# A change to a kernel

A Trainium2 kernel in raw Bass. Each change is traced through the code before it is run; then its result is given, and at the end why.

## The inputs

From the reference program:

~~~python
kernel_name = 'mk_prb_d2_jaxref_r8_7497d0'
~~~

The reference program's inputs, by name, type and shape:

~~~text
L0_attn_x: float32 [1, 2048, 128]
L0_attn_wq: float32 [1024, 128]
L0_attn_w_kv_down: float32 [64, 128]
L0_attn_w_k_up: float32 [1024, 64]
L0_attn_w_v_up: float32 [1024, 64]
L0_attn_wo: float32 [128, 1024]
L0_ffn_weight: float32 [128, 128]
L0_ffn_ln_gamma: float32 [128]
L0_ffn_ln_beta: float32 [128]
L1_attn_q_weight: float32 [128, 16, 8]
L1_attn_v_weight: float32 [128, 16, 8]
L1_attn_out_w: float32 [128, 128]
L1_attn_out_b: float32 [128]
L1_ffn_cn_w1: float32 [128, 128]
L1_ffn_cn_b1: float32 [128]
L1_ffn_cn_w2: float32 [128, 64]
L1_ffn_cn_b2: float32 [64]
L1_ffn_cn_w3: float32 [64, 32]
L1_ffn_cn_b3: float32 [32]
L1_ffn_cn_w4: float32 [32, 1]
L1_ffn_cn_b4: float32 [1]
L1_ffn_gc_w1: float32 [128, 64]
L1_ffn_gc_b1: float32 [64]
L1_ffn_gc_w2: float32 [64, 32]
L1_ffn_gc_b2: float32 [32]
L1_ffn_gc_w3: float32 [32, 1]
L1_ffn_gc_b3: float32 [1]
L1_ffn_adaptive_range: float32 [1]
~~~

## The kernel

This version passes the check below. Parts that the changes do not touch are left out, as marked.

~~~python
from contextlib import ExitStack
import concourse.bass as bass
from concourse import mybir
F32 = mybir.dt.float32
BF16 = mybir.dt.bfloat16
F16 = mybir.dt.float16
I32 = mybir.dt.int32
ALU = mybir.AluOpType
ACT = mybir.ActivationFunctionType
AX = mybir.AxisListType
P = 128
S = 2048
D = 128
H = 16
HD = 64
L = 64
PAIRS = H // 2
CH = 512
NCH = S // CH
NT = S // P
UNITS = sum((4 * c + 4) // 2 for c in range(NCH))
LAG = 2
HIGH_LAG = 4
PBUF = 4
MSHIFT = 2048.0
NEG = -1.0e30
LN_EPS, FFN_EPS, EPS, QB = 1e-5, 1e-3, 1e-5, 128.0
UNIT = [(c, k) for c in range(NCH) for k in range(0, 4 * c + 4, 2)]
CHUNK_END = {u: c for u, (c, k) in enumerate(UNIT) if k == 4 * c + 2}
PIECES = [(t, k, min(CH, (t + 1) * P - k)) for t in range(NT) for k in range(0, (t + 1) * P, CH)]
MAXES = len(PIECES)
PER_SLOT = 2
AHEAD = 12
ROPES = 4 * NCH
ROPE_FIRST = 2
SLOTS = 2 * UNITS
CHUNK_MAXED = {max(p for p, (t, _, _) in enumerate(PIECES) if t // 4 == c): c for c in range(NCH)}
def works_of_slot(w, more):
    def pieces(w):
        e, p = divmod((w + AHEAD) * PER_SLOT, MAXES)
        return [(e, p + j) for j in range(PER_SLOT)] if e < 2 or more else []
    first, second, last = [], [], []
    for e, p in pieces(w - 1):
        if p in CHUNK_MAXED:
            first.append(("mrow", CHUNK_MAXED[p], e))
    for (e, p), place in zip(pieces(w), (first, second)):
        place.append(("max", p, e))
    if more and 0 <= w - ROPE_FIRST < ROPES:
        second.append(("rope", w - ROPE_FIRST, 2))
    for lag, kind in ((1, "sum"), (2, "out")):
        e, u = divmod(w - lag, UNITS)
        if e >= 0 and u in CHUNK_END:
            last.append((kind, CHUNK_END[u], e))
    if w == SLOTS - 1:
        last += [("sum", NCH - 1, 1), ("out", NCH - 1, 1)]
    return first, second, last
def plan(first, more):
    n, slots = first, []
    for w in range(SLOTS):
        places = []
        for place in works_of_slot(w, more):
            places.append([(*use, n + j) for j, use in enumerate(place)])
            n += len(place)
        slots.append(places)
    return slots, n
PROLOGUE = [("rope", r) for r in range(ROPES)]
for _p in range(AHEAD * PER_SLOT):
    PROLOGUE += [("max", _p)] + ([("mrow", CHUNK_MAXED[_p])] if _p in CHUNK_MAXED else [])
PROLOGUE.pop()
BODY, _end = plan(len(PROLOGUE), True)
PER_PAIR = _end - len(PROLOGUE)
assert PER_PAIR % 2 == 0
LAST, _ = plan(len(PROLOGUE), False)
def build(nc, x, wqT, wqpT, wkT, wkpT, wv, woT, mats, cols, rows, cosT, sinT, out):
    with ExitStack() as ctx:
        def sb(name, shape, dt=F32):
            return ctx.enter_context(nc.sbuf_tensor(name, shape, dt))
        def ps(name, shape):
            return ctx.enter_context(nc.psum_tensor(name, shape, F32))
        def sem(name):
            return ctx.enter_context(nc.semaphore(name))
        ST = ps("ST", [P, 2, 2, CH])
        WK = ps("WK", [P, 2, CH])
        OU = ps("OU", [P, CH])
        RS = ps("RS", [P, CH])
        X = sb("X", [P, NT, D])
        XN = sb("XN", [P, NT, D])
        ACC = sb("ACC", [P, NT, D])
        XNT = sb("XNT", [P, S])
        XH = sb("XH", [P, S], F16)
        XL = sb("XL", [P, S], F16)
        LT = sb("LT", [P, S], F16)
        LS = sb("LS", [P, NT, 2, L], F16)
        COS = sb("COS", [P, S])
        SIN = sb("SIN", [P, S])
        WQH = sb("WQH", [P, 2, H * HD], F16)
        WQL = sb("WQL", [P, 2, H * HD], F16)
        WKH = sb("WKH", [P, 2, H * HD], F16)
        WKL = sb("WKL", [P, 2, H * HD], F16)
        GG = sb("GG", [P, H * D])
        MA = sb("MA", [P, mats.shape[1]])
        CO = sb("CO", [P, cols.shape[1]])
        RW = sb("RW", [1, rows.shape[1]])
        QS = sb("QS", [P, 2, S], F16)
        QM = sb("QM", [HD + 1, 2, S], F16)
        KK = sb("KK", [P, 2, S], F16)
        KL = sb("KL", [HD + 1, 2, S], F16)
        SG = sb("SG", [P, 4, S], F16)
        RA = sb("RA", [P, 2, CH])
        RB = sb("RB", [P, 2, CH])
        PR = sb("PR", [P, PBUF, 2, CH])
        PL = sb("PL", [P, PBUF, 2, CH], F16)
        OS = sb("OS", [P, 2, CH])
        RSS = sb("RSS", [P, 2, CH])
        RL = sb("RL", [P, 2, 4])
        MP = sb("MP", [P, NT, 4])
        NM = sb("NM", [P, NT])
        MM = sb("MM", [P, 2, 4], F16)
        MT = sb("MT", [4, 2, P], F16)
        ST6 = sb("ST6", [P, NT, 6])
        MV = sb("MV", [P, NT, 2])
        SD = sb("SD", [P, NT])
        RD = sb("RD", [P, NT])
        AM = sb("AM", [P, 4])
        AMG = sb("AMG", [P, 4])
        EX = sb("EX", [P, 4])
        IV = sb("IV", [P, 4])
        SC = sb("SC", [P, 8])
        TC = sb("TC", [P, 16])
        ONE = sb("ONE", [P, 32], BF16)
        IDB = sb("IDB", [P, P], BF16)
        IDH = sb("IDH", [P, P], F16)
        MK = sb("MK", [P, 2, P], BF16)
        SEL = sb("SEL", [P, 1])
        EPSC = sb("EPSC", [P, 2])
        WT = sb("WT", [P, 2 * D])
        RAW = PR[:, :, :, :].rearrange("p b j n -> p (b j n)")
        WQ = RAW[:, 0:2 * H * HD].rearrange("p (a n) -> p a n", a=2)
        WKU = RAW[:, 2 * H * HD:4 * H * HD].rearrange("p (a n) -> p a n", a=2)
        WV = QS[0:HD, :, :].bitcast(F32).rearrange("p s n -> p (s n)").rearrange("p (h a l) -> p h a l", h=H, a=2)
        WO = KK[0:HD, :, :].bitcast(F32).rearrange("p s n -> p (s n)").rearrange("p (h m) -> p h m", h=H)
        Z = SG[:, 0:2, :].bitcast(F32).rearrange("p a n -> p (a n)").rearrange("p (t d) -> p t d", d=D)
        ZT = XNT
        PH = PR[:, :, :, :].bitcast(BF16).rearrange("p b j (n two) -> p b j n two", two=2)[:, :, :, :, 1]
        def mat(n, rows_=P, cols_=D):
            return MA[0:rows_, n * D:n * D + cols_]
# ... lines 147 to 154 left out
        xn_ready, xnt_ready = sem("xn_ready"), sem("xnt_ready")
        xt_copied = sem("xt_copied")
        split_ready, am_ready, amg_ready = sem("split_ready"), sem("am_ready"), sem("amg_ready")
        wd_ready = sem("wd_ready")
        latt_ready, latt_used = sem("latt_ready"), sem("latt_used")
        lats_ready, lats_used = sem("lats_ready"), sem("lats_used")
        gg_ready, gg_used = sem("gg_ready"), sem("gg_used")
        const_ready = sem("const_ready")
        z_ready, zt_ready, zt_copied = sem("z_ready"), sem("zt_ready"), sem("zt_copied")
        zmax_ready, zmaxg_ready, wf_ready = sem("zmax_ready"), sem("zmaxg_ready"), sem("wf_ready")
        ffn_ready = sem("ffn_ready")
        rope_ready, max_ready, mrow_ready = sem("rope_ready"), sem("max_ready"), sem("mrow_ready")
        sum_ready, out_ready = sem("sum_ready"), sem("out_ready")
        rope_copied, rope_product, rope_summed = sem("rope_copied"), sem("rope_product"), sem("rope_summed")
        high_ready, low_ready = sem("high_ready"), sem("low_ready")
        stacked = [sem("slot0_stacked"), sem("slot1_stacked")]
        piece_done, mneg_ready, mparts_ready = sem("piece_done"), sem("mneg_ready"), sem("mparts_ready")
        mt_copied, mrow_stacked = sem("mt_copied"), [sem("mrow_stacked0"), sem("mrow_stacked1")]
        scores_ready, probs_ready, low_probs = sem("scores_ready"), sem("probs_ready"), sem("low_probs")
        unit_summed, chunk_copied = sem("unit_summed"), sem("chunk_copied")
        rl_ready, acc_ready = sem("rl_ready"), sem("acc_ready")
        x1_stats, x1_std, x1n, x1t, x1t_copied = (sem("x1_stats"), sem("x1_std"), sem("x1n"), sem("x1t"),
                                                  sem("x1t_copied"))
        m1_ready, m1_copied = sem("m1_ready"), sem("m1_copied")
        gc_mm, gc_act, gc_done = sem("gc_mm"), sem("gc_act"), sem("gc_done")
        cn_mm, cn_act, cn_tw, cn_out = sem("cn_mm"), sem("cn_act"), sem("cn_twist"), sem("cn_out")
        y_ready, y_done, stored = sem("y_ready"), sem("y_done"), sem("stored")
        block = ctx.enter_context(nc.Block())
        def bank_of(n):
            return n % 2
        def bank_read(kind, a, e, i):
            if kind == "rope":
                return rope_copied, i * ROPES + a + 1
            if kind == "max":
                return piece_done, i * (2 * MAXES) + e * MAXES + a + 1
            chunks = i * (2 * NCH) + e * NCH + a
            if kind == "mrow":
                return mt_copied, chunks + 1
            return (rl_ready, chunks + 1) if kind == "sum" else (acc_ready, chunks + NCH + 1)
        @block.sync
        def _(sp):
            sp.dma_start(X[:, :, :], x.rearrange("(t p) d -> p t d", p=P)).then_inc(x_in, 16)
            sp.dma_start(MA[:, :], mats).then_inc(m_in, 16)
            sp.dma_start(CO[:, :], cols).then_inc(m_in, 16)
            sp.dma_start(RW[:, :], rows).then_inc(m_in, 16)
            sp.dma_start(WQ[:, 0, :], wqT).then_inc(w_in, 16)
            sp.dma_start(WQ[:, 1, :], wqpT).then_inc(w_in, 16)
            for half in range(2):
                sp.dma_start(WKU[half * L:half * L + L, 0, :], wkT).then_inc(w_in, 16)
                sp.dma_start(WKU[half * L:half * L + L, 1, :], wkpT).then_inc(w_in, 16)
            sp.dma_start(COS[:, :], cosT).then_inc(t_in, 16)
            sp.dma_start(SIN[:, :], sinT).then_inc(t_in, 16)
            for half in range(2):
                sp.dma_start(WV[:, :, half, :], wv.rearrange("(h d) l -> d h l", d=HD)).then_inc(g_in, 16)
            sp.dma_start(WO[:, :, :], woT.rearrange("(h d) m -> d h m", d=HD)).then_inc(g_in, 16)
            def stack(slot):
                q0 = slot * HD
                for dst, part in ((QS[0:HD, slot, :], 0), (QS[HD:P, slot, :], 1), (QM[0:HD, slot, :], 0),
                                  (KK[0:HD, slot, :], 2), (KK[HD:P, slot, :], 2), (KL[0:HD, slot, :], 3)):
                    sp.dma_start(dst, SG[q0:q0 + HD, part, :]).then_inc(stacked[slot], 16)
            def mrow(i, e, c):
                sp.wait_ge(mt_copied, i * (2 * NCH) + e * NCH + c + 1)
                sp.dma_start(QM[HD:HD + 1, e % 2, c * CH:(c + 1) * CH], MT[:, c % 2, :]).then_inc(mrow_stacked[c % 2], 16)
            sp.wait_ge(low_ready, 2 * NCH)
            sp.wait_ge(high_ready, 2 * NCH)
            stack(0)
            stack(1)
            mrow(0, 0, 0)
            mrow(0, 0, 1)
            def pair(i, more):
                for e, c in ((0, 2), (0, 3), (1, 0), (1, 1)):
                    mrow(i, e, c)
                if more:
                    sp.wait_ge(low_ready, i * (2 * NCH) + 4 * NCH)
                    sp.wait_ge(high_ready, i * (2 * NCH) + 4 * NCH)
                    sp.wait_ge(scores_ready, i * SLOTS + UNITS)
                    stack(0)
                for e, c in ((1, 2), (1, 3)) + (((2, 0), (2, 1)) if more else ()):
                    mrow(i, e, c)
                if more:
                    sp.wait_ge(scores_ready, i * SLOTS + SLOTS)
                    stack(1)
            with sp.Fori(0, PAIRS - 1) as i:
                pair(i, True)
            pair(PAIRS - 1, False)
            for c in range(NCH):
                sp.wait_ge(y_done, c + 1)
                sp.dma_start(out.rearrange("(t p) d -> p t d", p=P)[:, 4 * c:4 * c + 4, :],
                             X[:, 4 * c:4 * c + 4, :]).then_inc(stored, 16)
            sp.wait_ge(stored, 16 * NCH)
        @block.tensor
        def _(pe):
            def tile_T(src_tile, c, copied, n):
                bank = ST[:, c // 2, c % 2, :]
                for t in range(4):
                    mm = pe.transpose(bank[:, t * P:(t + 1) * P], src_tile(4 * c + t), mat(IDENT))
                mm.then_inc(n, 1)
            pe.wait_ge(m_in, 48)
            for c in range(NCH):
                pe.wait_ge(xn_ready, 4 * c + 4)
                tile_T(lambda t: XN[:, t, :], c, None, xnt_ready)
            pe.wait_ge(wd_ready, 1)
            for c in range(NCH):
                pe.wait_ge(xt_copied, c + 1)
                pe.wait_ge(split_ready, c + 1)
                pe.matmul(ST[:, c // 2, c % 2, :], WT[:, 0:P], XNT[:, c * CH:(c + 1) * CH],
                          start=True, stop=True).then_inc(latt_ready, 1)
            for g in range(2):
                for t in range(8):
                    mm = pe.matmul(WK[:, g, t * L:(t + 1) * L], XNT[:, (8 * g + t) * P:(8 * g + t + 1) * P],
                                   WT[:, 0:L], start=True, stop=True, skip_group_check=True)
                mm.then_inc(lats_ready, 1)
            pe.wait_ge(g_in, 48)
            for h in range(H):
                bank = (OU, RS)[h // 4 % 2]
                if h % 4 == 0 and h >= 8:
                    pe.wait_ge(gg_used, h // 4 - 1)
                mm = pe.matmul(bank[:, h % 4 * D:(h % 4 + 1) * D],
                               WV[:, h, :, :].rearrange("d a l -> d (a l)"), WO[:, h, :],
                               start=True, stop=True, skip_group_check=True)
                if h % 4 == 3:
                    mm.then_inc(gg_ready, 1)
            for c in range(NCH):
                pe.wait_ge(latt_used, c + 1)
                pe.wait_ge(z_ready, 4 * c + 4)
                tile_T(lambda t: Z[:, t, :], c, None, zt_ready)
            pe.wait_ge(wf_ready, 1)
            for c in range(NCH):
                pe.wait_ge(zt_copied, c + 1)
                for t in range(4):
                    mm = pe.matmul(ST[:, c // 2, c % 2, t * P:(t + 1) * P],
                                   ZT[:, (4 * c + t) * P:(4 * c + t + 1) * P], WT[:, P:2 * P],
                                   start=True, stop=True, skip_group_check=True)
                mm.then_inc(ffn_ready, 1)
            pe.wait_ge(acc_ready, NCH)
            pe.wait_ge(lats_used, 2)
            pe.wait_ge(gg_used, 4)
            pe.wait_ge(const_ready, 1)
            pe.sem_inc(unit_summed, PBUF)
            def rope(r, n, pair_):
                kind, c, swapped = r // (2 * NCH), r // 2 % NCH, r % 2
                bank = WK[:, bank_of(n), :]
                cs = slice(c * CH, (c + 1) * CH)
                def w(t):
                    return t[:, swapped, 0:P] if isinstance(pair_, int) and pair_ == 0 else t[:, swapped, bass.ds(pair_ * P, P)]
                if kind == 0:
                    pe.matmul(bank, w(WQH), XH[:, cs], start=True, stop=False)
                    pe.matmul(bank, w(WQH), XL[:, cs], start=False, stop=False)
                    mm = pe.matmul(bank, w(WQL), XH[:, cs], start=False, stop=True)
                else:
                    pe.matmul(bank, w(WKH), LT[:, cs], start=True, stop=False)
                    mm = pe.matmul(bank, w(WKL), LT[:, cs], start=False, stop=True)
                mm.then_inc(rope_ready, 1)
            def max_piece(p, n, slot):
                t, k, w = PIECES[p]
                bank = WK[:, bank_of(n), 0:w]
                diagonal = k + w == (t + 1) * P
                mm = pe.matmul(bank, QS[:, slot, t * P:(t + 1) * P], KK[:, slot, k:k + w],
                               start=True, stop=not diagonal)
                if diagonal:
                    mm = pe.matmul(WK[:, bank_of(n), w - P:w], IDB[:, :], MK[:, 0, :], start=False, stop=True)
                mm.then_inc(max_ready, 1)
            def mrow(c, n, chunks):
                pe.wait_ge(mparts_ready, chunks + 1)
                pe.transpose(WK[:, bank_of(n), :].bitcast(F16)[0:4, 0:P], MM[:, c % 2, :], IDH[:, :])\
                    .then_inc(mrow_ready, 1)
            def scores(g, j):
                slot, (c, k0) = g // UNITS % 2, UNIT[g % UNITS]
                for k in (k0 + j,):
                    n0 = max(0, k - 4 * c) * P
                    bank = ST[:, g % 2, j, n0:CH]
                    q = slice(c * CH + n0, (c + 1) * CH)
                    diagonal = k >= 4 * c
                    pe.matmul(bank, KK[:, slot, k * P:(k + 1) * P], QS[:, slot, q], start=True, stop=False)
                    mm = pe.matmul(bank, KL[:, slot, k * P:(k + 1) * P], QM[:, slot, q],
                                   start=False, stop=not diagonal)
                    if diagonal:
                        mm = pe.matmul(ST[:, g % 2, j, n0:n0 + P], IDB[:, :], MK[:, 1, :],
                                       start=False, stop=True)
                if j == 1:
                    mm.then_inc(scores_ready, 1)
            def values(g):
                c, k0 = UNIT[g % UNITS]
                b = g % PBUF
                n0 = [max(0, k0 + j - 4 * c) * P for j in range(2)]
                for j in range(2):
                    pe.matmul(OU[:, n0[j]:CH], LS[:, k0 + j, :, :].rearrange("p a l -> p (a l)"),
                              PH[:, b, j, n0[j]:CH], start=(k0 + j == 0), stop=False, skip_group_check=True)
                for j in range(2):
                    pe.matmul(OU[HD * j:HD * j + HD, n0[j]:CH], LS[:, k0 + j, 0, :], PL[:, b, j, n0[j]:CH],
                              start=False, stop=(k0 == 4 * c + 2), skip_group_check=True)
                for j in range(2):
                    row = 0 if c == 0 else 64 * j
                    for part, src in enumerate((PH, PL)):
                        mm = pe.matmul(RS[row + 32 * part:row + 32 * part + 32, n0[j]:CH], ONE[:, :],
                                       src[:, b, j, n0[j]:CH], start=(k0 == 0 and (j == 0 or c > 0)),
                                       stop=(k0 == 4 * c + 2), skip_group_check=True)
                mm.then_inc(unit_summed, 1)
            def sums(e, c, n):
                rows_ = HD if c == 0 else P
                for t in range(4):
                    mm = pe.matmul(WK[:, bank_of(n), t:t + 1], RSS[0:rows_, c % 2, t * P:(t + 1) * P],
                                   SEL[0:rows_, :], start=True, stop=True, skip_group_check=True)
                mm.then_inc(sum_ready, 1)
            def outs(e, c, n, i):
                g = (GG[:, bass.ds(i * (2 * D) + e * D, D)] if not isinstance(i, int)
                     else GG[:, (2 * i + e) * D:(2 * i + e + 1) * D])
                for t in range(4):
                    mm = pe.matmul(WK[:, bank_of(n), t * P:(t + 1) * P], OS[:, c % 2, t * P:(t + 1) * P], g,
                                   start=True, stop=True, skip_group_check=True)
                mm.then_inc(out_ready, 1)
            def pair(i, slots, more):
                units = i * SLOTS
                used = []
                def work(kind, a, e, n):
                    if len(used) < 2:
                        pe.wait_ge(acc_ready, i * (2 * NCH) + NCH)
                        pe.wait_ge(piece_done, i * (2 * MAXES) + AHEAD * PER_SLOT)
                    else:
                        pe.wait_ge(*bank_read(*used[-2], i))
                    used.append((kind, a, e))
                    if kind == "rope":
                        rope(a, n, i + 1)
                    elif kind == "mrow":
                        mrow(a, n, i * (2 * NCH) + e * NCH + a)
                    elif kind == "max":
                        if a == 0:
                            pe.wait_ge(stacked[e % 2], i * 96 + 96 * (e // 2 + 1))
                        max_piece(a, n, e % 2)
                    else:
                        pe.wait_ge(chunk_copied, i * (2 * NCH) + e * NCH + a + 1)
                        if kind == "sum":
                            sums(e, a, n)
                        else:
                            outs(e, a, n, i)
                for w, (first, second, last) in enumerate(slots):
                    e = w // UNITS
                    g = w + LAG
                    made = g < SLOTS or more
                    for use in first:
                        work(*use)
                    if made:
                        c, k0 = UNIT[g % UNITS]
                        if k0 == 0:
                            pe.wait_ge(mrow_stacked[c % 2], i * 64 + 32 * (g // UNITS) + 16 * (c // 2) + 16)
                        pe.wait_ge(probs_ready, units + g - 1)
                        scores(g, 0)
                    for use in second:
                        work(*use)
                    if made:
                        scores(g, 1)
                    c, k0 = UNIT[w % UNITS]
                    if w == 0:
                        pe.wait_ge(acc_ready, i * (2 * NCH) + NCH)
                    elif k0 == 0:
                        pe.wait_ge(chunk_copied, i * (2 * NCH) + e * NCH + c)
                    pe.wait_ge(low_probs, units + w + 1)
                    values(w)
                    for use in last:
                        work(*use)
            for n, (kind, a) in enumerate(PROLOGUE):
                if n >= 2:
                    was, b = PROLOGUE[n - 2]
                    pe.wait_ge({"rope": rope_product, "max": piece_done, "mrow": mt_copied}[was], b + 1)
                if kind == "rope":
                    rope(a, n, 0)
                elif kind == "max":
                    if a == 0:
                        pe.wait_ge(stacked[0], 96)
                    max_piece(a, n, 0)
                else:
                    mrow(a, n, a)
            pe.wait_ge(mrow_stacked[0], 16)
            for g in range(LAG):
                scores(g, 0)
                scores(g, 1)
            with pe.Fori(0, PAIRS - 1) as i:
                pair(i, BODY, True)
            pair(PAIRS - 1, LAST, False)
            pe.wait_ge(chunk_copied, H * NCH)
            pe.matmul(OU[:, 0:D], mat(V1), mat(Q1), start=True, stop=True).then_inc(m1_ready, 1)
            pe.wait_ge(m1_copied, 1)
            pe.matmul(OU[:, 0:D], WT[:, 0:D], mat(WO1T), start=True, stop=True).then_inc(m1_ready, 1)
            pe.wait_ge(m1_copied, 2)
            pe.matmul(OU[:, 0:D], mat(Q1T), WT[:, D:2 * D], start=True, stop=True).then_inc(m1_ready, 1)
            pe.wait_ge(probs_ready, H * UNITS)
            for c in range(NCH):
                pe.wait_ge(x1n, 4 * c + 4)
                tile_T(lambda t: XN[:, t, :], c, None, x1t)
            pe.wait_ge(gc_done, 1)
            pe.matmul(RS[0:64, 0:1], mat(GW1, P, 64), TC[:, 4:5], start=True, stop=True).then_inc(gc_mm, 1)
            pe.wait_ge(gc_act, 1)
            pe.matmul(RS[0:32, 0:1], mat(GW2, 64, 32), TC[0:64, 5:6], start=True, stop=True).then_inc(gc_mm, 1)
            pe.wait_ge(gc_act, 2)
            pe.matmul(RS[:, 0:1], mat(GW3, 32, P), TC[0:32, 6:7], start=True, stop=True).then_inc(gc_mm, 1)
            pe.wait_ge(gc_act, 3)
            for cyc in range(3):
                for c in range(NCH):
                    n = cyc * NCH + c
                    cs = slice(c * CH, (c + 1) * CH)
                    bank, twist = ST[:, c // 2, c % 2, :], WK[:, c % 2, :]
                    if cyc == 0:
                        pe.wait_ge(x1t_copied, 4)
                    else:
                        pe.wait_ge(cn_out, n - NCH + 1)
                    if cyc == 0 and c == 0:
                        pe.wait_ge(acc_ready, H * NCH + 4)
                    if n >= 2:
                        pe.wait_ge(cn_out, n - 1)
                    src = XNT if cyc == 0 else COS
                    pe.matmul(twist, mat(PERM), src[:, cs], start=True, stop=True)
                    pe.matmul(bank, mat(CW1), src[:, cs], start=True, stop=True).then_inc(cn_mm, 1)
                    pe.wait_ge(cn_act, 4 * n + 1)
                    pe.matmul(bank[0:64, :], mat(CW2, P, 64), RA[:, 0, :], start=True, stop=True)\
                        .then_inc(cn_mm, 1)
                    pe.wait_ge(cn_act, 4 * n + 2)
                    pe.matmul(bank[0:32, :], mat(CW3, 64, 32), RA[0:64, 1, :], start=True, stop=True)\
                        .then_inc(cn_mm, 1)
                    pe.wait_ge(cn_act, 4 * n + 3)
                    pe.matmul(bank, mat(CW4, 32, P), RB[0:32, 0, :], start=True, stop=True).then_inc(cn_mm, 1)
            pe.wait_ge(m1_copied, 3)
            for c in range(NCH):
                pe.wait_ge(cn_out, 2 * NCH + NCH)
                bank = ST[:, c // 2, c % 2, :]
                for t in range(4):
                    ts = slice((4 * c + t) * P, (4 * c + t + 1) * P)
                    o = bank[:, t * P:(t + 1) * P]
                    pe.matmul(o, XNT[:, ts], GG[:, 0:D], start=True, stop=False, skip_group_check=True)
                    pe.matmul(o, COS[:, ts], mat(IDENT), start=False, stop=False, skip_group_check=True)
                    mm = pe.matmul(o, RW[:, D:2 * D], RW[:, 0:D], start=False, stop=True, skip_group_check=True)
                mm.then_inc(y_ready, 1)
        @block.vector
        def _(v):
            chain = [0]
            def link(ins):
                chain[0] += 1
                ins.then_inc(dve, 1)
                v.wait_ge(dve, chain[0])
            def stats(src, eps_col, ready, std):
                for t in range(NT):
                    last = v.bn_stats(ST6[:, t, :], src[:, t, :])
                link(last)
                for t in range(NT):
                    last = v.bn_aggr(MV[:, t, :], ST6[:, t, :])
                last.then_inc(ready, 1)
                v.wait_ge(std, 1)
                link(v.reciprocal(RD[:, :], SD[:, :]))
# ... lines 502 to 594 left out
                v.wait_ge(ffn_ready, c + 1)
                v.scalar_tensor_tensor(out=ACC[:, 4 * c:4 * c + 4, :].rearrange("p t d -> p (t d)"),
                                       in0=ST[:, c // 2, c % 2, :], scalar=SC[:, 5:6],
                                       in1=X[:, 4 * c:4 * c + 4, :].rearrange("p t d -> p (t d)"),
                                       op0=ALU.mult, op1=ALU.add).then_inc(acc_ready, 1)
            v.wait_ge(t_in, 32)
            def max_of(p, n, h):
                t, k, w = PIECES[p]
                v.wait_ge(max_ready, h * MAXES + p + 1)
                v.tensor_reduce(MP[:, t, k // CH:k // CH + 1], WK[:, bank_of(n), 0:w], AX.X, ALU.max)\
                    .then_inc(piece_done, 1)
            def mneg(c, i, e):
                chunks = i * (2 * NCH) + e * NCH + c
                v.wait_ge(piece_done, (i * (2 * MAXES) + e * MAXES) + max(p for p, d in CHUNK_MAXED.items() if d == c) + 1)
                best = MP[:, 4 * c:4 * c + 4, 0]
                if c:
                    v.tensor_reduce(NM[:, 4 * c:4 * c + 4], MP[:, 4 * c:4 * c + 4, 0:c + 1], AX.X, ALU.max)\
                        .then_inc(mneg_ready, 1)
                    best = NM[:, 4 * c:4 * c + 4]
                    v.wait_ge(mneg_ready, i * (2 * NCH - 2) + e * (NCH - 1) + c)
                if not (isinstance(i, int) and i == 0 and e == 0 and c < 2):
                    v.wait_ge(mrow_ready, chunks - 1)
                v.tensor_scalar(MM[:, c % 2, :], best, -1.0 / MSHIFT, None, ALU.mult).then_inc(mparts_ready, 1)
            def mrow_copy(c, n, chunks):
                v.wait_ge(mrow_ready, chunks + 1)
                v.tensor_copy(MT[:, c % 2, :], WK[:, bank_of(n), :].bitcast(F16)[0:4, 0:P]).then_inc(mt_copied, 1)
            def low_of(g, units):
                c, k0 = UNIT[g % UNITS]
                b = g % PBUF
                v.wait_ge(probs_ready, units + g + 1)
                if k0 < 4 * c:
                    last = v.tensor_tensor(PL[:, b, :, :], PR[:, b, :, :], PH[:, b, :, :], ALU.subtract)
                else:
                    for j in range(2):
                        n0 = (k0 + j - 4 * c) * P
                        last = v.tensor_tensor(PL[:, b, j, n0:CH], PR[:, b, j, n0:CH], PH[:, b, j, n0:CH],
                                               ALU.subtract)
                last.then_inc(low_probs, 1)
            def recip(c, n, chunks):
                v.wait_ge(sum_ready, chunks + 1)
                v.reciprocal(RL[:, c % 2, :], WK[:, bank_of(n), 0:4]).then_inc(rl_ready, 1)
            def add_out(c, n, chunks):
                v.wait_ge(out_ready, chunks + 1)
                v.wait_ge(rl_ready, chunks + 1)
                v.wait_ge(acc_ready, chunks + NCH)
                for t in range(4):
                    a = ACC[:, 4 * c + t, :]
                    last = v.scalar_tensor_tensor(out=a, in0=WK[:, bank_of(n), t * P:(t + 1) * P],
                                                  scalar=RL[:, c % 2, t:t + 1], in1=a,
                                                  op0=ALU.mult, op1=ALU.add)
                last.then_inc(acc_ready, 1)
            def works(uses, i):
                for kind, a, e, n in uses:
                    h = i * 2 + e
                    chunks = i * (2 * NCH) + e * NCH + a
                    if kind == "max":
                        t, k, _ = PIECES[a]
                        if k == 0 and t % 4 == 0:
                            v.wait_ge(mparts_ready, i * (2 * NCH) + e * NCH + t // 4)
                        max_of(a, n, h)
                        if a in CHUNK_MAXED:
                            mneg(CHUNK_MAXED[a], i, e)
                    elif kind == "mrow":
                        v.wait_ge(mrow_stacked[a % 2], i * 64 + 32 * e + 16 * (a // 2))
                        mrow_copy(a, n, chunks)
                    elif kind == "sum":
                        recip(a, n, chunks)
                    elif kind == "out":
                        add_out(a, n, chunks)
            def pair(i, slots):
                for w, (first, second, last) in enumerate(slots):
                    low_of(w, i * SLOTS)
                    works(first, i)
                    works(second, i)
                    works(last, i)
            for n, (kind, a) in enumerate(PROLOGUE):
                if kind == "rope":
                    r, c, swapped = a, a // 2 % NCH, a % 2
                    v.wait_ge(rope_ready, r + 1)
                    if r >= 2 and swapped == 0:
                        v.wait_ge(low_ready, r // 2)
                    v.tensor_tensor(RB[:, swapped, :], WK[:, bank_of(n), :],
                                    (COS, SIN)[swapped][:, c * CH:(c + 1) * CH], ALU.mult)\
                        .then_inc(rope_product, 1)
                elif kind == "max":
                    max_of(a, n, 0)
                    if a in CHUNK_MAXED:
                        mneg(CHUNK_MAXED[a], 0, 0)
                else:
                    mrow_copy(a, n, a)
            with v.Fori(0, PAIRS - 1) as i:
                pair(i, BODY)
            pair(PAIRS - 1, LAST)
            v.wait_ge(acc_ready, H * NCH + 4)
            for t in range(NT):
                last = v.bn_stats(ST6[:, t, :], ACC[:, t, :])
            link(last)
            for t in range(NT):
                last = v.bn_aggr(MV[:, t, :], ST6[:, t, :])
            last.then_inc(x1_stats, 1)
            v.wait_ge(x1_std, 1)
            link(v.reciprocal(RD[:, :], SD[:, :]))
            for t in range(NT):
                v.tensor_scalar(XN[:, t, :], ACC[:, t, :], MV[:, t, 0:1], RD[:, t:t + 1],
                                ALU.subtract, ALU.mult).then_inc(x1n, 1)
            v.wait_ge(m1_ready, 1)
            v.tensor_tensor(WT[:, 0:D], OU[:, 0:D], mat(BLK), ALU.mult).then_inc(m1_copied, 1)
            v.wait_ge(m1_ready, 2)
            v.tensor_copy(WT[:, D:2 * D], OU[:, 0:D]).then_inc(m1_copied, 1)
            v.wait_ge(m1_ready, 3)
            v.tensor_copy(GG[:, 0:D], OU[:, 0:D]).then_inc(m1_copied, 1)
            link(v.tensor_scalar(TC[:, 10:11], CO[:, C_B4:C_B4 + 1], 0.5, None, ALU.mult))
            link(v.tensor_scalar(TC[:, 11:12], CO[:, G_B3:G_B3 + 1], 0.5, None, ALU.mult))
            v.wait_ge(x1t_copied, 4)
            link(v.tensor_reduce(TC[:, 7:8], XNT[:, :], AX.X, ALU.add))
            v.tensor_scalar(TC[:, 4:5], TC[:, 7:8], 1.0 / S, None, ALU.mult).then_inc(gc_done, 1)
            v.wait_ge(gc_act, 3)
            link(v.tensor_scalar(TC[:, 8:9], TC[:, 7:8], 0.7, None, ALU.mult))
            link(v.tensor_scalar(TC[:, 0:1], TC[:, 8:9], CO[:, AR:AR + 1], 0.1, ALU.mult, ALU.add))
            link(v.tensor_scalar(TC[:, 1:2], CO[:, AR:AR + 1], 0.3, None, ALU.mult))
            for n in range(3 * NCH):
                c = n % NCH
                cs = slice(c * CH, (c + 1) * CH)
                src = XNT if n < NCH else COS
                v.wait_ge(cn_act, 4 * n + 4)
                link(v.tensor_scalar(RB[:, 1, :], RB[:, 1, :], TC[:, 1:2], TC[:, 0:1], ALU.mult, ALU.add))
                link(v.tensor_tensor(RB[:, 1, :], RB[:, 1, :], WK[:, c % 2, :], ALU.mult))
                v.tensor_tensor(COS[:, cs], src[:, cs], RB[:, 1, :], ALU.add).then_inc(cn_out, 1)
            for c in range(NCH):
                v.wait_ge(y_ready, c + 1)
                v.tensor_tensor(X[:, 4 * c:4 * c + 4, :].rearrange("p t d -> p (t d)"),
                                ACC[:, 4 * c:4 * c + 4, :].rearrange("p t d -> p (t d)"),
                                ST[:, c // 2, c % 2, :], ALU.add).then_inc(y_done, 1)
        @block.scalar
        def _(act):
            act.wait_ge(var_ready, 1)
            act.activation(SD[:, :], MV[:, :, 1], ACT.Sqrt, bias=EPSC[:, 0:1]).then_inc(std_ready, 1)
            for c in range(NCH):
                act.wait_ge(xnt_ready, c + 1)
                act.activation(XNT[:, c * CH:(c + 1) * CH], ST[:, c // 2, c % 2, :], ACT.Copy)\
                    .then_inc(xt_copied, 1)
            act.wait_ge(var_ready, 2)
            act.activation(SD[:, :], MV[:, :, 1], ACT.Sqrt, bias=EPSC[:, 1:2]).then_inc(std_ready, 1)
            for c in range(NCH):
                act.wait_ge(zt_ready, c + 1)
                act.wait_ge(lats_ready, 2)
                act.wait_ge(split_ready, NCH)
                act.activation(ZT[:, c * CH:(c + 1) * CH], ST[:, c // 2, c % 2, :], ACT.Copy)\
                    .then_inc(zt_copied, 1)
            def high(k, n):
                kind, c = divmod(k, NCH)
                act.wait_ge(rope_summed, n + 1)
                act.activation(SG[:, 2 * kind, c * CH:(c + 1) * CH], RB[:, 0, :], ACT.Copy).then_inc(high_ready, 1)
            def probs(g, units):
                c, k0 = UNIT[g % UNITS]
                act.wait_ge(scores_ready, units + g + 1)
                act.wait_ge(unit_summed, units + g + 1)
                if k0 < 4 * c:
                    last = act.activation(PR[:, g % PBUF, :, :], ST[:, g % 2, :, :], ACT.Exp, scale=SC[:, 0:1])
                else:
                    for j in range(2):
                        n0 = (k0 + j - 4 * c) * P
                        last = act.activation(PR[:, g % PBUF, j, n0:CH], ST[:, g % 2, j, n0:CH], ACT.Exp,
                                              scale=SC[:, 0:1])
                last.then_inc(probs_ready, 1)
            def copy_chunk(e, c, w, i):
                act.wait_ge(unit_summed, i * SLOTS + PBUF + w + 1)
                if e == 0 and c < 2:
                    act.wait_ge(acc_ready, i * (2 * NCH) + NCH)
                else:
                    act.wait_ge(out_ready, i * (2 * NCH) + e * NCH + c - 1)
                rows_ = HD if c == 0 else P
                act.activation(RSS[0:rows_, c % 2, :], RS[0:rows_, :], ACT.Copy)
                act.activation(OS[:, c % 2, :], OU[:, :], ACT.Copy).then_inc(chunk_copied, 1)
            def rope_copy(r, n, i):
                act.wait_ge(rope_ready, i * ROPES + ROPES + r + 1)
                act.wait_ge(rope_product, i * ROPES + ROPES + r - 1)
                act.activation(RA[:, r % 2, :], WK[:, bank_of(n), :], ACT.Copy).then_inc(rope_copied, 1)
            def pair(i, slots, more):
                for w, (first, second, last) in enumerate(slots):
                    k, odd = divmod(w - ROPE_FIRST - HIGH_LAG, 2)
                    if more and not odd and 0 <= k < 2 * NCH:
                        if k == 0:
                            act.wait_ge(stacked[0], i * 96 + 96)
                            act.wait_ge(stacked[1], i * 96 + 96)
                        high(k, i * (2 * NCH) + 2 * NCH + k)
                    for kind, a, e, n in second:
                        if kind == "rope":
                            rope_copy(a, n, i)
                    if w + LAG < SLOTS or more:
                        probs(w + LAG, i * SLOTS)
                    e, u = divmod(w, UNITS)
                    if u in CHUNK_END:
                        copy_chunk(e, CHUNK_END[u], w, i)
            for k in range(2 * NCH):
                high(k, k)
            for g in range(LAG):
                probs(g, 0)
            with act.Fori(0, PAIRS - 1) as i:
                pair(i, BODY, True)
            pair(PAIRS - 1, LAST, False)
            act.wait_ge(x1_stats, 1)
            act.activation(SD[:, :], MV[:, :, 1], ACT.Sqrt, bias=EPSC[:, 0:1]).then_inc(x1_std, 1)
# ... lines 798 to 823 left out
        def _(pool):
# ... lines 825 to 830 left out
            def rotated(k):
                kind, c = divmod(k, NCH)
                return 2 * kind, slice(c * CH, (c + 1) * CH)
            def add(k, n):
                pool.wait_ge(rope_product, n * 2 + 2)
                pool.tensor_tensor(RB[:, 0, :], RB[:, 0, :], RB[:, 1, :], ALU.add).then_inc(rope_summed, 1)
            def low(k, n):
                part, cs = rotated(k)
                pool.wait_ge(high_ready, n + 1)
                pool.tensor_tensor(SG[:, part + 1, cs], RB[:, 0, :], SG[:, part, cs], ALU.subtract)\
                    .then_inc(low_ready, 1)
            for k in range(2 * NCH):
                add(k, k)
                low(k, k)
            with pool.Fori(0, PAIRS - 1) as i:
                for k in range(2 * NCH):
                    part, cs = rotated(k)
# ... lines 848 to 855 left out
def causal(transposed):
    import numpy as np
    m = np.triu(np.full((P, P), NEG, np.float32), 1)
    return m.T if transposed else m
def rotary():
    import numpy as np
    inv = (1.0 / np.float32(10000.0) ** (np.arange(0, HD, 2, dtype=np.float32) / np.float32(HD))).astype(np.float32)
    ang = (np.arange(S, dtype=np.float32)[None, :] * inv[:, None]).astype(np.float64)
    cos, sin = np.cos(ang).astype(np.float32), np.sin(ang).astype(np.float32)
    return np.concatenate([cos] * 4), np.concatenate([-sin, sin] * 2)
def twist():
    import numpy as np
    m = np.zeros((D, D), np.float32)
    for target, (source, sign) in enumerate(((2, 1), (3, -1), (0, -1), (1, 1))):
        for j in range(32):
            m[source * 32 + j, target * 32 + j] = sign
    return m
def kernel(**inputs):
# ... lines 874 to 878 left out
    def swapped(w):
        return w.reshape(H, 2, HD // 2, -1)[:, ::-1].reshape(H * HD, -1)
    def wide(a):
        a = a if a.ndim == 2 else a[None, :]
        full = np.zeros((P, D), np.float32)
        full[:a.shape[0], :a.shape[1]] = a
        return full
    def every(v, n=P):
        return np.broadcast_to(v.reshape(1, -1), (n, v.size))
# ... lines 888 to 891 left out
    mats = [np.eye(P, dtype=np.float32), np.concatenate([wd, wd], 1), g["L0_ffn_weight"],
            every(g["L0_ffn_ln_gamma"]), every(g["L0_ffn_ln_beta"]), causal(False), causal(True),
            q1, q1.T, v1, g["L1_attn_out_w"].T, blocks, twist(),
            g[c + "w1"], g[c + "w2"], g[c + "w3"], np.broadcast_to(g[c + "w4"], (32, P)),
# ... lines 896 to 904 left out
    arrays = dict(
# ... lines 906 to 908 left out
        cosT=cos, sinT=sin)
    nc = bacc.Bacc("TRN2", target_bir_lowering=False, num_devices=1)
    arrays = {k: np.ascontiguousarray(a) for k, a in arrays.items()}
    args = {k: nc.dram_tensor(k, a.shape, mb.dt.from_np(a.dtype), kind="ExternalInput").ap()
            for k, a in arrays.items()}
    args["out"] = nc.dram_tensor("out", (S, D), F32, kind="ExternalOutput").ap()
# ... lines 915 to 918 left out
~~~

## The check

Each version is built for the chip and then run in the instruction-level simulator with its race detector on. The run must end, and the outputs must be finite and agree with the reference within bounds. A version can fail by a data race, a semaphore race, a deadlock, NaN or inf, wrong values, a read of memory that it has not written, or a refusal by the build. The simulator fills memory that was never written with NaN and refuses most reads of bytes that still belong to an earlier tile.

## Change 1, to the kernel above

~~~diff
--- before.py
+++ after.py
@@ -19,7 +19,7 @@
 NCH = S // CH
 NT = S // P
 UNITS = sum((4 * c + 4) // 2 for c in range(NCH))
-LAG = 2
+LAG = 3
 HIGH_LAG = 4
 PBUF = 4
 MSHIFT = 2048.0
@@ -30,7 +30,7 @@
 PIECES = [(t, k, min(CH, (t + 1) * P - k)) for t in range(NT) for k in range(0, (t + 1) * P, CH)]
 MAXES = len(PIECES)
 PER_SLOT = 2
-AHEAD = 12
+AHEAD = 13
 ROPES = 4 * NCH
 ROPE_FIRST = 2
 SLOTS = 2 * UNITS
@@ -66,7 +66,6 @@
 PROLOGUE = [("rope", r) for r in range(ROPES)]
 for _p in range(AHEAD * PER_SLOT):
     PROLOGUE += [("max", _p)] + ([("mrow", CHUNK_MAXED[_p])] if _p in CHUNK_MAXED else [])
-PROLOGUE.pop()
 BODY, _end = plan(len(PROLOGUE), True)
 PER_PAIR = _end - len(PROLOGUE)
 assert PER_PAIR % 2 == 0
@@ -221,8 +220,9 @@
             stack(1)
             mrow(0, 0, 0)
             mrow(0, 0, 1)
+            mrow(0, 0, 2)
             def pair(i, more):
-                for e, c in ((0, 2), (0, 3), (1, 0), (1, 1)):
+                for e, c in ((0, 3), (1, 0), (1, 1)):
                     mrow(i, e, c)
                 if more:
                     sp.wait_ge(low_ready, i * (2 * NCH) + 4 * NCH)
@@ -234,6 +234,7 @@
                 if more:
                     sp.wait_ge(scores_ready, i * SLOTS + SLOTS)
                     stack(1)
+                    mrow(i, 2, 2)
             with sp.Fori(0, PAIRS - 1) as i:
                 pair(i, True)
             pair(PAIRS - 1, False)
@@ -661,11 +662,12 @@
                         recip(a, n, chunks)
                     elif kind == "out":
                         add_out(a, n, chunks)
-            def pair(i, slots):
+            def pair(i, slots, more):
                 for w, (first, second, last) in enumerate(slots):
-                    low_of(w, i * SLOTS)
                     works(first, i)
                     works(second, i)
+                    if w + 1 < SLOTS or more:
+                        low_of(w + 1, i * SLOTS)
                     works(last, i)
             for n, (kind, a) in enumerate(PROLOGUE):
                 if kind == "rope":
@@ -681,10 +683,13 @@
                     if a in CHUNK_MAXED:
                         mneg(CHUNK_MAXED[a], 0, 0)
                 else:
+                    if a == 2:
+                        v.wait_ge(mrow_stacked[0], 16)
                     mrow_copy(a, n, a)
+            low_of(0, 0)
             with v.Fori(0, PAIRS - 1) as i:
-                pair(i, BODY)
-            pair(PAIRS - 1, LAST)
+                pair(i, BODY, True)
+            pair(PAIRS - 1, LAST, False)
             v.wait_ge(acc_ready, H * NCH + 4)
             for t in range(NT):
                 last = v.bn_stats(ST6[:, t, :], ACC[:, t, :])
~~~

### Trace

1. The hunks, in order.
   - `LAG` goes 2 → 3. It sets how many units `scores` runs before the loop on PE, how many `probs` on ACT, and `g = w + LAG` in the loops. It touches `ST`, `PR`, `scores_ready` and `probs_ready`.
   - `AHEAD` goes 12 → 13. It changes the pieces placed in `PROLOGUE` and each slot, and the wait `AHEAD * PER_SLOT`.
   - `PROLOGUE.pop()` is removed, so the last prologue work stays.
   - sync: `mrow(0, 0, 2)` moves ahead of the loop, `(0, 2)` leaves the pair list, and `mrow(i, 2, 2)` is added at the end. These touch `QM` row 64, `MT` and `mrow_stacked[0]`.
   - vector `pair`: `low_of(w + 1)` now follows the two work lists. This touches `PL` and `low_probs`.
   - vector prologue: a wait on `mrow_stacked[0]` before `mrow_copy(2)`, then `low_of(0, 0)`, and a `more` argument.

2. Work counts. `PIECES` holds 4 + 8 + 12 + 16 = 40 pieces, so `MAXES` is 40, and `CHUNK_MAXED` is {3: 0, 11: 1, 23: 2, 39: 3}. Before, 24 pieces ended with piece 23 plus its mrow, which the pop dropped; slot 0 then made it from `pieces(-1)` = 22, 23. Now the prologue runs pieces 0 to 25 and keeps mrow 2 after piece 23. `pieces(-1)` gives 24, 25, so slot 0 does not repeat it. Slot 39 gives pieces 24, 25 of e = 2, and `pieces(38)` gives piece 23 of e = 2, so mrow (2, 2) lands in slot 39. A pair holds 16 + 80 + 8 + 8 + 8 = 120 works, which is even. The assert holds, and the banks `n % 2` keep their parity.

3. First WK waits of a pair. The last two prologue works are max 24 and max 25, and the wait `i * (2 * MAXES) + AHEAD * PER_SLOT` is 26 for i = 0, which covers both. For later pairs the last two works are sum and out, covered by `acc_ready`. These waits agree.

4. Is `mrow_stacked[0]` still unambiguous? In the prologue DVE waits for 16 before `mrow_copy(2)`, and sync issues `mrow(0, 0, 2)` only after `mt_copied` reaches 3. The DMA of chunk 0 has therefore landed before the next DMA on that semaphore starts. For (2, 2) the DVE wait is i·64 + 64 + 16 = i·64 + 80, which is five stacked rows: (0,0), (0,2), (1,0), (1,2), (2,0). Sync's new `mrow(i, 2, 2)` waits for i·8 + 11 copies, which slot 39 supplies. The increment-by-16 waits stay distinct here.

5. Can the moved `low_of` deadlock? DVE slot w waits for `probs_ready` w + 2, which is unit w + 1. ACT issues that unit in its slot w − 2, or before the loop. PE `values(w)` needs `low_probs` w + 1, given by DVE slot w − 1, or by `low_of(0, 0)` for w = 0. At w = 39 of a body pair, `low_of(40)` serves the next pair's unit 0; in the last pair `w + 1 < SLOTS or more` stops it. Every wait points back to an earlier slot, so no cycle appears.

6. `PR` reuse. `probs(g)` waits for `unit_summed` ≥ units + g + 1, with 4 credits given at the start. Unit g − 4 must be summed before its `PR` buffer is rewritten. With g = w + 3 at slot w this needs `values(w - 1)`, already issued on PE. Four buffers suffice for a lead of three.

7. `ST` reuse in the loop. `ST` has two unit buffers, `g % 2`. In `pair` the lines are `pe.wait_ge(probs_ready, units + g - 1)` and then `scores(g, 0)`. At w = 0, g = 3, the wait is 2, so unit 1 has been read before unit 3 overwrites `ST[:, 1]`. At w = 20, g = 23, the wait is 22, covering units 0 to 21. At w = 39, g = 42, the wait is 41, covering unit 40. The loop is guarded.

8. `ST` reuse before the loop. The printed lines are:
   `pe.wait_ge(mrow_stacked[0], 16)`
   `for g in range(LAG):`
   `scores(g, 0)` and `scores(g, 1)`.
   With LAG = 2 the trips were g = 0 and g = 1, one per buffer. With LAG = 3 there is a trip g = 2, whose bank is `ST[:, 2 % 2, j, n0:CH]`, that is `ST[:, 0]`. Who reads `ST[:, 0]` then? ACT's `probs(0, 0)` waits for `scores_ready` ≥ 1 and `unit_summed` ≥ 1, then runs two diagonal activations with `n0` = 0 and 128 over `ST[:, 0, j, n0:CH]`.

9. Does anything order that read before `scores(2, 0)`? `scores` contains only matmuls and the `scores_ready` increment; it holds no wait. Between `scores(0, 1)` and `scores(2, 0)` PE has only the matmuls of unit 1. No wait on `probs_ready` stands in the prologue; PE's first is in slot 0, for g = 3. `UNIT[2]` is (1, 0), so `n0` = 0 and neither block is diagonal: the start matmul covers all 512 columns of the bank ACT reads. The increment for unit 0 lets ACT start while PE goes straight on. The write of unit 2 and the read of unit 0 are thus unordered, on the same bank and all quadrants. The Trainium skill's PSUM page says that a TensorE write and a ScalarE read on one bank and quadrant at once collide, are not arbitrated, and return wrong data.

10. Could an earlier wait cover it indirectly? The DVE prologue ends with `low_of(0, 0)`, which waits for `probs_ready` 1, but PE does not wait on `low_probs` until `values(0)` in slot 0, after g = 2 is issued. It closes nothing.

11. A second gap in the same lines. `scores(2, j)` uses `q` = 512 to 1023, so it reads `QM[:, 0, 512:1024]`, row 64 included. That row comes from sync's `mrow(0, 0, 1)`, which increments `mrow_stacked[1]`. The prologue waits only on `mrow_stacked[0]`. The loop's guard `if k0 == 0: pe.wait_ge(mrow_stacked[c % 2], ...)` would have caught g = 2 under LAG = 2, at w = 0, but now starts at g = 3, with k0 = 2. The new DVE wait is also on index 0. The DMA page says that data has landed only once the full increment has arrived, and no engine in PE's chain has waited for that one, so PE's read of the row is unordered with the DMA write. The DMA is issued many pieces earlier, so it probably has landed, but nothing proves it.

12. Weighing. The work placement, the stacked-row counts, the `PR` buffers and the vector reordering agree. Nothing found would stop the build, and no cycle was found before the prologue scores. The fault met first is in PE's prologue: the third unit goes into a two-unit `ST` with no wait for `probs_ready`. It is unordered on every schedule, and ACT becomes ready just as PE continues. The missing `mrow_stacked[1]` wait is a second unordered pair in the same instructions. Wrong values could follow, but the forecast is that the race detector reports first, on `ST` or on `QM`.

Verdict before the run: it fails with a data race (chance of passing: 3 in 100).

### Result

The version failed with a data race.

~~~text
RaceCondition: Single-core race (core 0)
READ(QM) without proper synchronization with prior op WRITE(QM) that updates mrow_stacked1 to 16, but this READ only waited on mrow_stacked1 >= 0. The prior op is SDMA packets on HWDGE queue of SP (qSPDynamicHW) engines 0,1,2,3 (#28 on engine 0).
Prior Instruction I-84 :  SP DMACopy wait:S[mt_copied]>=2 out=[dt.float16@QM_set+262656:[[4096, 1], [128, 4], [1, 128]]] in=[dt.float16@MT_set+128:[[256, 4], [1, 1], [1, 128]]] queue=qSPDynamicHW mode=Copy oob_is_err=True cce_op=AluOpType.bypass single_packet=False ant_dge_precooked=False  update:S[mrow_stacked1]+=16
Current Instruction I-434 :  PE Matmult out=[dt.float32@ST_set:[[2048, 128], [1, 512]]] in=[dt.float16@QM_set+512:[[4096, 65], [1, 512]], dt.float16@KL_set:[[4096, 65], [1, 128]]] start_tensor_calc=False stop_tensor_calc=True tile_size=(128, 128) tile_position=(0, 0) 
~~~

## Trying a fix

Step 11 found this: I-434 is `scores(2, 0)` reading `QM` row 64, columns 512 on, and I-84 is `mrow(0, 0, 1)` raising `mrow_stacked1` to 16, for which PE waited only >= 0. The unordered `ST[:, 0]` reuse of steps 8 and 9 sits in the same trip, so both waits are due there.

~~~diff
--- before.py
+++ after.py
@@ -428,4 +428,7 @@
             pe.wait_ge(mrow_stacked[0], 16)
             for g in range(LAG):
+                if g >= 2:
+                    pe.wait_ge(mrow_stacked[1], 16)
+                    pe.wait_ge(probs_ready, g - 1)
                 scores(g, 0)
                 scores(g, 1)
~~~

Before unit 2, PE now waits for the full 16 of chunk 1's row and for `probs_ready` 1, ACT's last read of `ST[:, 0]`. Neither wait depends on unit 2, so no cycle arises. The next increment of `mrow_stacked[1]`, from (0, 3), follows a DVE wait for 16 and cannot make the count ambiguous. The loop's slot counts agree when recounted; left-out Pool lines and a fault hidden later in the loop remain the risk. Chance of passing: 87 in 100.

The patched version passed the check.

The patched version passed the check; it was not run on a chip. Both waits cure their faults: the one on `mrow_stacked[1]` answers the reported race, and the one on `probs_ready` orders the reuse of `ST[:, 0]`, though neither was run alone. Unit 2's scores no longer overlap `probs(0, 0)`. Units 0 and 1 still run ahead freely, and the lead of three and `AHEAD = 13` stay.

## Why change 1 failed

The deciding rule is on the Trainium skill's DMA page: data has landed only at the full increment. A wait for 16 on `mrow_stacked[0]` says nothing of a row that a later DMA brings under `mrow_stacked[1]`.

Before the change, unit 2 was first issued in slot 0. There the guard under `if k0 == 0:` waited for `mrow_stacked[1]` 16, and `pe.wait_ge(probs_ready, units + g - 1)` waited for 1, which protected `ST[:, 0]`. With `LAG = 3` both begin at g = 3, and the guard skips it.

A chip could therefore read a stale row, though the DMA is issued long before (not run). The `ST` overlap would likely be a PSUM collision there as well.

The trace in hindsight. The forecast of a data race was right. Step 11 holds the reported cause. Step 12 is false in its order: "The fault met first is in PE's prologue: the third unit goes into a two-unit `ST`"; the message names `QM`, which the trace had ranked second. Steps 8 and 9 on `ST` hold in the code, but no message shows that race; the patched version lacks it. The recounts agree: 120 works per pair, 26 prologue pieces, 80 for chunk (2, 2), 11 copies. The pass supports steps 2 to 7, the absence of deadlock included, but step 5's "Every wait points back to an earlier slot" is too wide: `max_of` in DVE slot w waits for `max_ready` from PE's slot w, and `probs(w + LAG)` in ACT slot w waits for scores that PE issues in its slot w. Whether the row had landed in time stays open.

To carry over. When a pipeline lead such as `LAG` grows, list for each extra unit in the prologue every wait that the loop used to run before it, those for its inputs as well as for its output buffer, and check that the prologue has each one or another wait that gives the same order.
